# A change to a kernel

A Trainium2 kernel in raw Bass. Each change is traced through the code before it is run; then its result is given, and at the end why.

## The inputs

From the reference program:

~~~python
kernel_name = 'mk_flamingo_gated_d1_seqx_r4_c88f54'
~~~

The reference program's inputs, by name, type and shape:

~~~text
x: float32 [32, 112, 256]
ctx_1024: float32 [32, 375, 256]
g_xattn: float32 [1]
g_ffn: float32 [1]
L0_xattn_Wq: float32 [256, 256]
L0_xattn_bq: float32 [256]
L0_xattn_Wk: float32 [256, 256]
L0_xattn_bk: float32 [256]
L0_xattn_Wv: float32 [256, 256]
L0_xattn_bv: float32 [256]
L0_xattn_Wo: float32 [256, 256]
L0_xattn_bo: float32 [256]
L0_xattn_w1: float32 [64, 3]
L0_xattn_b1: float32 [64]
L0_xattn_w2: float32 [64, 64]
L0_xattn_b2: float32 [64]
L0_xattn_w3: float32 [1, 64]
L0_xattn_b3: float32 [1]
L0_ffn_w_gate: float32 [1024, 256]
L0_ffn_w_up: float32 [1024, 256]
L0_ffn_w_down: float32 [256, 1024]
~~~

## The kernel

This version passes the check below. Parts that the changes do not touch are left out, as marked.

~~~python
import math
from contextlib import ExitStack
import concourse.bass as bass
from concourse import mybir
F32 = mybir.dt.float32
BF16 = mybir.dt.bfloat16
ALU = mybir.AluOpType
ACT = mybir.ActivationFunctionType
AX = mybir.AxisListType
B, SQ, SK, D = 32, 112, 375, 256
H, DK = 16, 16
P = 128
C = D // P
# ... lines 14 to 19 left out
F = 1024
FC = F // P
# ... lines 22 to 37 left out
K_AHEAD = 2
Q_AHEAD = 2
V_LAG = 2
BACK = 26
O_LAG = 4
P_LAG = 5
LN_GROUPS = [(0, 1), (1, 4), (4, 10)]
HOMED = 4
LN2 = math.log(2.0)
TILES = B * SQ // P
GROUP = 2
# ... lines 49 to 58 stand in the diff
def gated_block(nc, x_d, ctx_d, cst, out_d):
    qbounce = nc.dram_tensor("qbounce", (KRING, PARTS, DK * H, SQ), BF16).ap()
    x2_d = nc.dram_tensor("x2_dram", (B, SQ, D), F32).ap()
    x2_rows = x2_d.rearrange("b s d -> (b s) d")
    out_rows = out_d.rearrange("b s d -> (b s) d")
    es = ExitStack()
    with es:
        def sb(name, shape, dt=F32):
            return es.enter_context(nc.sbuf_tensor(name, shape, dt))
        def ps(name, shape, dt=F32):
            return es.enter_context(nc.psum_tensor(name, shape, dt))
        def sem(name):
            return es.enter_context(nc.semaphore(name))
        wq, wk, wv, wo = (sb(f"w{n}_sb", [P, C, D]) for n in "qkvo")
        bq, bk = sb("bq_sb", [P, C]), sb("bk_sb", [P, C])
        bv, bo = sb("bv_sb", [P, D]), sb("bo_sb", [P, D])
# ... lines 75 to 78 left out
        ident, identb = sb("ident_sb", [P, P]), sb("identb_sb", [P, P], BF16)
# ... lines 80 to 83 left out
        xn, xnt = sb("xn", [SQ, D]), sb("xnt", [P, C, SQ])
# ... lines 85 to 104 left out
        rl, on, onn, ong = sb("rl", [SQ, H]), sb("on", [SQ, D]), sb("onn", [SQ, D]), sb("ong", [SQ, D])
        ot = sb("ot", [P, C, SQ])
        xa, xm, x2 = sb("xa", [SQ, 2, D]), sb("xm", [SQ, 2, D]), sb("x2", [SQ, 2, D])
        xt = sb("xt", [P, 2, D])
# ... lines 109 to 112 left out
        def x_row(b):
            return x_in_pt[:, b * D:(b + 1) * D]
        FW = D * F // P
# ... lines 116 to 121 left out
        st2, mv2 = sb("st2", [P, TILES, 6]), sb("mv2", [P, TILES, 2])
        rstd2, vpe2, less_half = sb("rstd2", [P, TILES]), vpe, sb("less_half", [P, 1])
        xmax, xsc, xinv = sb("xmax", [P, TILES]), sb("xsc", [P, TILES]), sb("xinv", [P, TILES])
        xneg = xinv
        gsc, usc = sb("gsc", [P, TILES]), sb("usc", [P, TILES])
        hmax, hrec, hinv, ysc = sb("hmax", [P, TILES]), sb("hrec", [P, TILES]), sb("hinv", [P, TILES]), sb("ysc", [P, TILES])
        xl = ctxt[:, 2:4].rearrange("p i c k -> p (i c k)")[:, 0:2 * GROUP * D].rearrange("p (i g d) -> p i g d", i=2, g=GROUP)
        fxn = ex[:, :, :].rearrange("p a k -> p (a k)")[:, 0:2 * GROUP * D].rearrange("p (i g d) -> p i g d", i=2, g=GROUP)
        fxq = qp[:, :, :, :, :].rearrange("p i r c q -> p (i r c q)")[:, 0:2 * GROUP * D].rearrange("p (i g d) -> p i g d", i=2, g=GROUP)
# ... lines 131 to 133 left out
        room_at = [0]
        def roomy(ring, elements, bf16=False):
            first = room_at[0]
            each = elements // 2 if bf16 else elements
            room_at[0] = first + ring * each
            view = room.ap().bitcast(BF16) if bf16 else room.ap()
            scale = 2 if bf16 else 1
            return [view[:, scale * (first + i * each):scale * (first + (i + 1) * each)] for i in range(ring)]
        sg, hhf = roomy(2, F), roomy(HHRING, F + FLOOR)
        hh = [v[:, 0:F] for v in hhf]
# ... lines 144 to 150 stand in the diff
            return [slice(0, F // 2), slice(F // 2, F)] if n == TILES - 1 else [slice(0, F)]
        def step_of(n):
            return n // GROUP if n < TILES - GROUP else n - (TILES - GROUP) // GROUP
        def in_step(j):
# ... lines 155 to 160 stand in the diff
        def need(k):
            return (P * k + P - 1) // SQ
        def xqt(k):
            slot = k % (GROUP * TAILED)
            home, at = (in_kp, slot) if slot < 17 else (in_kf, slot - 17) if slot < EARLY_TILES else (in_ctx, slot - EARLY_TILES)
            return home[:, at * D:(at + 1) * D].rearrange("p (c r) -> p c r", c=C)
        p_s = [ps(f"p_s{i}", [P, 2, 512]) for i in range(2)]
        p_t = [ps(f"p_t{i}", [P, 512]) for i in range(2)]
        p_o = ps("p_o", [P, 512])
        p_m = ps("p_m", [P, 512])
        RIDE, RIDE_H, RIDE_G = SK, H // 4 * SQ, H // 4 * SQ + 2 * H
        ride = [p_s[i][:, :, RIDE:RIDE + SQ] for i in range(2)]
# ... lines 173 to 181 left out
        tail_ride = p_s[0][:, 1, 0:C * SQ].rearrange("p (c q) -> p c q", c=C)
        p_g, p_u = p_s[0], p_s[1]
        p_y = [p_o, p_m]
        def st_home(r, i):
            return p_s[1][:, i, :] if r + BACK >= TAIL and r % 2 == 1 else p_t[i][:, :]
        def ride_of(t, m5):
            return last_ride if m5 == B - 1 else tail_ride if t >= TAIL else ride[t % 2]
        def p_xq(i):
            home = p_s[0].ap().bitcast(BF16).rearrange("p b k -> p (b k)") if i < EARLY_GROUPS else p_t[1].ap().bitcast(BF16)
            return home[:, 0:GROUP * D].rearrange("p (g c r) -> p g c r", g=GROUP, c=C)
# ... lines 192 to 209 left out
        s_qd = sem("s_q_in_dram")
        s_s, s_max, s_e1, s_bn = sem("s_scores"), sem("s_max"), sem("s_exp1"), sem("s_bn")
        s_mp, s_mpx, s_mt, s_mtc, s_mrow = sem("s_m_split"), sem("s_m_chain"), sem("s_m_transposed"), sem("s_m_copied"), sem("s_m_rows")
        s_feat, s_fx, s_fr = sem("s_feats"), sem("s_feat_chain"), sem("s_feat_recip")
        s_h1, s_g1, s_h2, s_g2, s_h3, s_lt, s_ltx, s_c = (sem(f"s_mlp_{i}") for i in ("h1", "g1", "h2", "g2", "h3", "logt", "clip", "c"))
        s_st, s_e2, s_pv, s_oc = sem("s_scores_t"), sem("s_exp2"), sem("s_pv"), sem("s_o_copied")
        s_ob, s_rl, s_on, s_onx, s_ong = (sem(f"s_o_{i}") for i in ("back", "recip", "normed", "guard_chain", "guarded"))
        s_ott, s_otc, s_op, s_xb, s_x2 = sem("s_ot"), sem("s_ot_copied"), sem("s_o_projected"), sem("s_xb"), sem("s_x2")
        s_wl = [sem(f"s_f_weights{i}") for i in range(3)]
        s_gfl, s_abs, s_tot, s_tn, s_scl, s_fw = (sem(f"s_f_{i}") for i in (
# ... lines 220 to 238 stand in the diff
        WRAW_AT, ABS_AT, TOT_AT, VA_AT = (6, 1, 3), ((13, 14), (9, 10), (11, 12)), 15, (20, 25, 26)
# ... lines 240 to 245 stand in the diff
        FIRST_STACK, X2_AT = -10, -8
        REST_VAR, REST_SQRT, REST_RSTD = 6 * SLOTS + 6, 6 * SLOTS + 7, 7 * SLOTS + 1
        def ln_group(x):
            return next(i for i, (first, end) in enumerate(LN_GROUPS) if first <= x < end)
        def pair_at(t, lag):
            j, off = divmod(t - PAIR_AT - lag, 3)
            return j if off == 0 and 0 <= j < PAIRS else None
        def count(per_batch, n, extra=0):
            return per_batch * n + extra
        def ring_count(per_use, n, ring):
            return per_use * (n // ring + 1)
# ... lines 257 to 282 left out
        def pair_of(n):
            return n % 2 == 0 and 2 <= n <= B
        def roomy_row(n):
            return pair_of(n) and n < B
        def queries_at(n):
            return 0 if roomy_row(n - 1) else 1
        def turned(t):
            n, p = divmod(t, SLOTS)
            x = n + 1 + Q_AHEAD if p == 7 and pair_of(n) else n + Q_AHEAD if p == 0 and not pair_of(n - 1) else B
            return x if 0 <= x < B else None
# ... lines 293 to 299 stand in the diff
            return SLOTS * n + 5 if n > B - 2 else SLOTS * (n + n % 2) + 7
        def stat_load_slot(b):
            return SLOTS * (b + P_LAG + 1) + 6 if b + P_LAG + 2 > B - 2 else SLOTS * (b + P_LAG + 2)
        def group_at(t, lag):
            i, odd = divmod(t - X_AT - lag, 2)
            return i if odd == 0 and 0 <= i < TAILED else None
        def timeline(slot, tile):
            for t in range(-SLOTS * K_AHEAD, SLOTS * (B + P_LAG + 1) + 7):
                slot(t)
                if t in BETWEEN:
                    tile(BETWEEN[t])
            for s in range(len(BETWEEN), TILES + Y_LAG + 3):
# ... lines 312 to 314 left out
        def _(sp):
# ... lines 316 to 321 left out
            def load_x(i):
                first, end = LN_GROUPS[i]
                sp.dma_start(x_in_pt[:, first * D:end * D].rearrange("s (b d) -> s b d", d=D), x_d[first:end].rearrange("b s d -> s b d")).then_inc(s_xs[i], 16)
# ... lines 325 to 342 left out
                    dst = kst[0][i * DK:(i + 1) * DK].rearrange("d (h c) k -> d h c k", c=C)[:, :, 0, 0:SK]
                    sp.dma_start(dst, kp[:, 0, 0, part, :]).then_inc(s_kst[0], 16)
            def stack_k(f, c):
                sp.wait_ge(s_kp2, count(2, f, c + 1))
                for i, part in enumerate(K_STACK):
                    dst = kst[f % KRING][i * DK:(i + 1) * DK].rearrange("d (h c) k -> d h c k", c=C)[:, :, c, 0:SK]
                    sp.dma_start(dst, kp[:, f % 2, c, part, :]).then_inc(s_kst[f % KRING], 16)
            def bounce_q(f):
                sp.wait_ge(s_qp2, count(1, f, 1))
                sp.dma_start(qbounce[f % KRING].rearrange("r (p c) q -> p r (c q)", c=C),
# ... lines 353 to 359 stand in the diff
            def slot(t):
                n, p = divmod(t, SLOTS)
                f = n + 2
                if p == 1 and 0 <= n and n + 3 < B:
                    if n + 3 >= CRING:
                        sp.wait_ge(s_vmm, count(3, n + 3 - CRING, 3))
                    load_ctx(n + 3)
                if p == 3 and 0 <= n - 1 < B:
                    b = n - 1
                    sp.wait_ge(s_mtc, count(1, b, 1))
# ... lines 370 to 407 left out
                for k in range(TILES):
                    if t == stat_load_slot(need(k)):
                        sp.wait_ge(s_x2d[need(k) % 2], ring_count(16, need(k), 2))
                        if k >= 2:
                            sp.wait_ge(s_bn2, count(1, k - 2, 1))
                        else:
                            sp.wait_ge(s_pbn, PAIRS)
                        sp.dma_start(xt[:, k % 2, :], x2_rows[P * k:P * (k + 1)]).then_inc(s_xl2[k % 2], 16)
                i = group_at(t, -3)
                if i is not None:
                    if i == 0:
                        sp.wait_ge(s_vmm, count(3, 27, 3))
# ... lines 420 to 448 stand in the diff
            pool.wait_ge(s_prp, PRP_ONES)
            nc.gpsimd.memset(stacks[0:MROW + PARTS, :, :, SK:SKP].rearrange("p i h k -> p (i h) k"), 0.0).then_inc(s_prp, 1)
            pool.wait_ge(s_prp, PRP_ONES + 1)
            nc.gpsimd.memset(room[MROW:MROW + PARTS, 0:H * SKP // 2], TWO_ONES).then_inc(s_prp, 1)
# ... lines 453 to 459 stand in the diff
                    pool.wait_ge(s_kp2, 2)
                if b >= 2:
                    pool.wait_ge(s_kst[(b - 2) % KRING], ring_count(192, b - 2, KRING))
                hi, mid, lo = (kp[:, b % 2, c, i] for i in range(PARTS))
                done = count(6, b, 3 * c) if b == 0 else count(6, b, 3 * c - 3)
                nc.gpsimd.tensor_scalar(hi, kf[:, c], 1.0, 0.0, ALU.mult, ALU.add).then_inc(s_kx, 1)
                pool.wait_ge(s_kx, done + 1)
                nc.gpsimd.tensor_tensor(kf[:, c], kf[:, c], hi, ALU.subtract).then_inc(s_kx, 1)
                pool.wait_ge(s_kx, done + 2)
                nc.gpsimd.tensor_scalar(mid, kf[:, c], 1.0, 0.0, ALU.mult, ALU.add).then_inc(s_kx, 1)
                pool.wait_ge(s_kx, done + 3)
                nc.gpsimd.tensor_tensor(lo, kf[:, c], mid, ALU.subtract).then_inc(s_kp2, 1)
            def split_q(b):
# ... lines 473 to 477 left out
                nc.gpsimd.tensor_scalar(hi, qf[:, :, :], 1.0, 0.0, ALU.mult, ALU.add).then_inc(s_qx, 1)
# ... lines 479 to 482 left out
                nc.gpsimd.tensor_scalar(mid, qf[:, :, :], 1.0, 0.0, ALU.mult, ALU.add).then_inc(s_qx, 1)
# ... lines 484 to 486 left out
            def slot(t):
                n, p = divmod(t, SLOTS)
                m, m5 = n - O_LAG, n - P_LAG
                if p == 0 and 0 <= n - 1 < B:
# ... lines 491 to 495 left out
                    nc.gpsimd.tensor_scalar(nmp[:, 0], src, 1.0, 0.0, ALU.mult, ALU.add).then_inc(s_mpx, 1)
# ... lines 497 to 499 left out
                    nc.gpsimd.tensor_scalar(nmp[:, 1], nmr[:, :], 1.0, 0.0, ALU.mult, ALU.add).then_inc(s_mpx, 1)
# ... lines 501 to 510 left out
                if p == 1 and 0 <= m5 < B:
# ... lines 512 to 515 left out
                    pool.wait_ge(s_xm[m5 % 2], ring_count(16, m5, 2))
                    nc.gpsimd.tensor_tensor(xm[:, m5 % 2, :], xm[:, m5 % 2, :], bo[0:SQ, :], ALU.add).then_inc(s_xb, 1)
                if p == 3 and 0 < n + Q_AHEAD < B:
                    split_q(n + Q_AHEAD)
                if p == 2 and pair_of(n):
# ... lines 521 to 530 left out
                    nc.gpsimd.tensor_scalar(fe[:, :], me, even / odd, 0.0, ALU.mult, ALU.add).then_inc(s_fx, 1)
                    nc.gpsimd.tensor_tensor(fb[:, :], me, mo, ALU.subtract).then_inc(s_fx, 1)
                    upto(1)
                    nc.gpsimd.tensor_tensor(fa[:, :], fe[:, :], mo, ALU.add).then_inc(s_fx, 1)
                    upto(3)
                    nc.gpsimd.tensor_scalar(fe[:, :], fb[:, :], even * odd / SK, 0.0, ALU.mult, ALU.add).then_inc(s_fx, 1)
                    nc.gpsimd.tensor_tensor(fc[:, :], ve, vo, ALU.add).then_inc(s_fx, 1)
                    nc.gpsimd.tensor_tensor(prod[:, :, :], sumq[:, t0:t0 + 2, :], sumk[:, t0:t0 + 2, :], ALU.mult).then_inc(s_fx, 1)
                    upto(4)
                    nc.gpsimd.tensor_tensor(fe[:, :], fe[:, :], fb[:, :], ALU.mult).then_inc(s_fx, 1)
                    upto(6)
                    nc.gpsimd.tensor_tensor(prodm[:, :, :, :], prod[:, :, :].unsqueeze(2).to_broadcast([P, 2, HG, C]),
                                            hmask[:, :].unsqueeze(1).unsqueeze(3).to_broadcast([P, 2, HG, C]), ALU.mult).then_inc(s_fx, 1)
                    upto(7)
                    nc.gpsimd.tensor_tensor(fc[:, :], fc[:, :], fe[:, :], ALU.add).then_inc(s_fx, 1)
                if p == 4 and pair_of(n):
                    j = n // 2
                    pool.wait_ge(s_fr, j)
                    nc.gpsimd.tensor_tensor(fd[:, :], fa[:, :], fa[:, :], ALU.mult).then_inc(s_feat, 1)
                    pool.wait_ge(s_feat, 2 * j - 1)
                    pool.wait_ge(s_fx, 9 * j)
                    nc.gpsimd.tensor_tensor(fd[:, :], fd[:, :], fc[:, :], ALU.mult).then_inc(s_feat, 1)
                if (p == 5 and n >= 0 or t == X2_AT) and 1 < n + 3 < B:
# ... lines 554 to 556 left out
                    if x >= HOMED:
                        pool.wait_ge(s_xa[x % 2], ring_count(16, x - HOMED, 2))
                    nc.gpsimd.tensor_scalar(xn[:, :], xa[:, x % 2, :] if x >= HOMED else x_row(x), mv[:, x, 0:1], rstd[:, x:x + 1], ALU.subtract, ALU.mult).then_inc(s_xn, 1)
                if p == 4 and 0 <= n + K_AHEAD < B:
                    split_k(n + K_AHEAD, 0)
                if p == 7 and 0 <= m < B:
# ... lines 563 to 568 left out
                    nc.gpsimd.tensor_tensor(ong[:, :], onn[:, :], on[:, :], ALU.add).then_inc(s_ong, 1)
                if t == 13:
                    pool.wait_ge(s_w, 16 * WEIGHTS)
                    pool.wait_ge(s_pra, 1)
                    nc.gpsimd.tensor_scalar(bo[:, :], bo[:, :], tg[:, 0:1], 0.0, ALU.mult, ALU.add).then_inc(s_smallw, 1)
                    for j, s in enumerate((1.0 / (SQ * SK), -1.0 / SQ, 1.0 / (SQ * (SK - 1.0) * (SK // 2) ** 2))):
                        nc.gpsimd.tensor_scalar(w1b[:, j], w1b[:, j], s, 0.0, ALU.mult, ALU.add).then_inc(s_smallw, 1)
                for h in range(2):
                    if t == SCALE_AT[0][h]:
                        pool.wait_ge(s_tn, TN_SCALE)
                        nc.gpsimd.tensor_scalar(wraw[0][:, in_half(h)], wraw[0][:, in_half(h)], wscale[:, 0:1], ROUND, ALU.mult, ALU.add).then_inc(s_sc0, 1)
                if t == UNCLIPPED_AT[2][1]:
                    pool.wait_ge(s_scl, 4)
                    nc.gpsimd.tensor_scalar(wq8[2][:, in_half(1)], wraw[2][:, in_half(1)], 1.0, -ROUND, ALU.mult, ALU.add).then_inc(s_raw2, 1)
# ... lines 583 to 592 left out
                    pool.wait_ge(s_raw, 5)
                    pool.wait_ge(s_raw2, 1)
                    nc.gpsimd.tensor_scalar(wq8[i][:, in_half(h)], wq8[i][:, in_half(h)], 1.0, -1.0, ALU.min, ALU.max).then_inc(s_fw, 1)
                i = group_at(t, 2)
                if i is not None:
                    quant_group(i)
                i = group_at(t, -1)
                if i is not None:
                    centre_group(i)
                if t == POW_AT:
                    inverse_roots(0, EARLY_TILES, 0)
# ... lines 604 to 622 stand in the diff
                pool.wait_ge(s_gr, count(1, i, 1))
                if i == 0:
                    pool.wait_ge(s_qd, 16 * B)
                if i >= 2:
                    pool.wait_ge(s_gt, count(1, i - 2, 1))
                nc.gpsimd.tensor_scalar(fxq[:, i % 2], fxn[:, i % 2], 1.0, -ROUND, ALU.mult, ALU.add).then_inc(s_gq, 1)
# ... lines 629 to 635 stand in the diff
                    if n == in_step(j)[0]:
                        first, end = n, n + len(in_step(j))
                        pool.wait_ge(s_hmx, end)
                        if j == 0:
                            pool.wait_ge(s_tn, TN_TGD)
                        nc.gpsimd.tensor_scalar(ysc[:, first:end], hmax[:, first:end], tgd[:, 0:1], 1.0 / 127.0, ALU.mult, ALU.mult).then_inc(s_ysc, 1)
                    k = n + 1
                    if on_pool(k):
                        pool.wait_ge(s_hinv, count(1, step_of(k), 1))
                        if k >= HRING:
                            pool.wait_ge(s_hq, count(1, k - HRING, 1))
                        nc.gpsimd.tensor_scalar(hr[k % HRING], hh[k % HHRING], hinv[:, k:k + 1], ROUND, ALU.mult, ALU.add).then_inc(s_hrp, 1)
                    pool.wait_ge(*rounded(n))
                    if n >= HRING:
                        pool.wait_ge(s_ht[n % HRING], ring_count(16, n - HRING, HRING))
                    half = halves(n)[0]
                    nc.gpsimd.tensor_scalar(hq[n % HRING][:, half], hr[n % HRING][:, half], 1.0, -ROUND, ALU.mult, ALU.add).then_inc(s_hq, 1)
# ... lines 653 to 662 stand in the diff
                    inverse_roots(EARLY_TILES, TILES, 1)
                if s in LATE_AT:
                    centre_group(LATE_AT[s])
            timeline(slot, tile)
        @block.vector
        def _(dve):
            steps = [0]
            def chain(ins, done, at):
                steps[0] += 1
                ins.then_inc(done, 1)
                dve.wait_ge(done, at)
            def ln_stats(i):
# ... lines 675 to 682 left out
                chain(nc.vector.tensor_scalar(vpe[0:SQ, first:end], mv[:, first:end, 1], EPS, None, ALU.add), s_ln, count(4, i, 3))
# ... lines 684 to 689 left out
            nc.vector.tensor_scalar(xn[:, :], x_row(0), mv[:, 0, 0:1], rstd[:, 0:1], ALU.subtract, ALU.mult).then_inc(s_xn, 1)
            dve.wait_ge(s_wq, 32)
            chain(nc.vector.tensor_scalar(wq[:, :, :], wq[:, :, :], 0.25, None, ALU.mult), s_pre, 1)
            chain(nc.vector.tensor_scalar(bq[:, :], bq[:, :], 0.25, None, ALU.mult), s_pre, WQ)
# ... lines 694 to 708 left out
            def setup(t):
# ... lines 710 to 714 left out
                if t == -14:
# ... lines 716 to 719 left out
                    nc.vector.tensor_scalar(xn[:, :], x_row(1), mv[:, 1, 0:1], rstd[:, 1:2], ALU.subtract, ALU.mult).then_inc(s_xn, 1)
                if t == -6:
                    dve.wait_ge(s_k, 16)
                    chain(nc.vector.tensor_copy(identb[:, :], ident[:, :]), s_pre, IDB)
                j = pair_at(t, PAIR_BN - PAIR_AT)
                if j is not None:
                    b = LN_REST + 2 * j
                    dve.wait_ge(s_xp[j % len(passing)], ring_count(16, j, len(passing)))
# ... lines 728 to 737 left out
                if t == REST_VAR:
                    dve.wait_ge(s_pag, PAIRS)
                    nc.vector.tensor_scalar(vpe[0:SQ, LN_REST:B], mv[:, LN_REST:B, 1], EPS, None, ALU.add).then_inc(s_ln, 1)
# ... lines 741 to 743 left out
            def slot(t):
                n, p = divmod(t, SLOTS)
                m, m5 = n - O_LAG, n - P_LAG
                def copy_v(b, ch):
# ... lines 748 to 752 left out
                    nc.vector.tensor_tensor(va[b % VRING][0:KEYS[ch], ch, :, 0:DK], p_m[0:KEYS[ch], 0:D].rearrange("k (h d) -> k h d", d=DK),
                                            bv[0:KEYS[ch], :].rearrange("k (h d) -> k h d", d=DK), ALU.add).then_inc(s_vc, 1)
# ... lines 755 to 761 left out
                if p == queries_at(n) + 1 and 0 <= n + Q_AHEAD < B:
# ... lines 763 to 766 left out
                    nc.vector.tensor_tensor(qf[:, :, :], p_m[:, 0:C * SQ].rearrange("p (c q) -> p c q", c=C),
                                            bq[:, :].unsqueeze(2).to_broadcast([P, C, SQ]), ALU.add).then_inc(s_qc, 1)
                    dve.wait_ge(s_qc, count(1, b, 1))
                    nc.vector.tensor_reduce(sumq[:, b % SRING, :], qf[:, :, :], axis=AX.X, op=ALU.add).then_inc(s_qs, 1)
                if p == 4 and 0 <= m5 < B:
                    dve.wait_ge(s_op, count(1, m5, 1))
                    dve.wait_ge(s_xb, count(1, m5, 1))
                    if m5 >= 2:
                        dve.wait_ge(s_x2d[m5 % 2], ring_count(16, m5 - 2, 2))
                    nc.vector.scalar_tensor_tensor(out=x2[:, m5 % 2, :], in0=p_m[0:SQ, 0:D], scalar=tg[0:SQ, 0:1], in1=xm[:, m5 % 2, :],
                                                   op0=ALU.mult, op1=ALU.add).then_inc(s_x2, 1)
                if p == 6 and 0 <= m < B:
# ... lines 779 to 784 left out
                    nc.vector.tensor_tensor(on[:, :].rearrange("q (h d) -> q h d", d=DK), ob[:, :, 0:DK],
                                            rl[:, :].unsqueeze(2).to_broadcast([SQ, H, DK]), ALU.mult).then_inc(s_on, 1)
# ... lines 787 to 809 left out
                if 0 <= t < SLOTS * B:
                    nc.vector.tensor_reduce(nm[:, n % RING, 2 * p:2 * p + 2], p_s[t % 2][0:SQ, :, 0:SK], axis=AX.X, op=ALU.max,
                                            negate=True).then_inc(s_max, 1)
                now = [k for k in range(TILES) if t == stat_slot(need(k))]
                for k in now:
                    dve.wait_ge(s_xl2[k % 2], ring_count(16, k, 2))
# ... lines 816 to 818 left out
                for k in now:
                    dve.wait_ge(s_bn2, k + 1)
                    nc.vector.bn_aggr(mv2[:, k], st2[:, k]).then_inc(s_ag, 1)
                setup(t)
                if t == TOT_AT:
                    dve.wait_ge(s_tot, 1)
                    nc.vector.tensor_scalar(wtot[:, :], p_t[0][:, 0:3], 1.0 / (D * F), None, ALU.mult).then_inc(s_tn, 1)
# ... lines 826 to 830 left out
                    nc.vector.tensor_tensor(tgd[:, :], tgf[:, :], wtot[:, 2:3], ALU.mult).then_inc(s_tn, 1)
# ... lines 832 to 840 left out
                    rows_scale(0, EARLY_TILES, 0)
            def rows_var(first, end, j):
                dve.wait_ge(s_ag, end)
                nc.vector.tensor_scalar(vpe2[:, first:end], mv2[:, first:end, 1], EPS, None, ALU.add).then_inc(s_ln2, 1)
            def rows_scale(first, end, j):
                dve.wait_ge(s_pw2, j + 1)
                dve.wait_ge(s_gx, count(3, end // GROUP))
                nc.vector.tensor_tensor(rstd2[:, first:end], rstd2[:, first:end], xsc[:, first:end], ALU.mult).then_inc(s_ln2, 1)
                dve.wait_ge(s_ln2, count(2, j, 2))
                nc.vector.tensor_scalar(gsc[:, first:end], rstd2[:, first:end], wtot[:, 0:1], None, ALU.mult).then_inc(s_gs, 1)
# ... lines 851 to 857 stand in the diff
                dve.wait_ge(s_gx, count(3, i, 2))
                nc.vector.reciprocal(xinv[:, of], xsc[:, of]).then_inc(s_gx, 1)
                if i < TAILED:
                    dve.wait_ge(s_gx, count(3, i, 3))
                    for g in range(GROUP):
                        k = GROUP * i + g
                        last = nc.vector.tensor_scalar(fxn[:, i % 2, g], fxn[:, i % 2, g], xinv[:, k:k + 1], ROUND, ALU.mult, ALU.add)
                    last.then_inc(s_gr, 1)
            def copy_group(i):
                dve.wait_ge(s_gt, count(1, i, 1))
                if i == EARLY_GROUPS:
                    dve.wait_ge(s_vmm, 3 * B)
                if i == 0:
                    dve.wait_ge(s_kp2, count(2, B - 1, 2))
                    for b in (B - 2, B - 1):
                        dve.wait_ge(s_kst[b % KRING], ring_count(192, b, KRING))
# ... lines 874 to 879 left out
            def tile(s):
                if s == LATE_POW_AT:
                    rows_var(EARLY_TILES, TILES, 1)
                if s == RSTD_LATE:
                    rows_scale(EARLY_TILES, TILES, 1)
                if s - 6 in LATE_AT:
                    copy_group(LATE_AT[s - 6])
                n = s
                if 0 <= n < TILES:
                    dve.wait_ge(s_sg, count(1, n, 1))
                    dve.wait_ge(s_u, count(1, n, 1))
                    dve.wait_ge(s_gs, 4 if n >= EARLY_TILES else 2)
                    if n >= HHRING:
                        dve.wait_ge(*rounded(n - HHRING))
                    nc.vector.scalar_tensor_tensor(out=hh[n % HHRING].rearrange("p (b k) -> p b k", b=2), in0=p_u[:, :, :], scalar=usc[:, n:n + 1],
# ... lines 895 to 901 stand in the diff
                        first, end = in_step(j)[0], n + 1
                        dve.wait_ge(s_hmx, count(1, n, 1))
                        nc.vector.reciprocal(hrec[:, first:end], hmax[:, first:end]).then_inc(s_hrec, 1)
                if s - 1 in LATE_AT:
                    x_group(LATE_AT[s - 1])
                n = s - Y_LAG - 1
# ... lines 908 to 918 stand in the diff
                    half = halves(n)[1]
# ... lines 920 to 925 stand in the diff
            def load_w(dst, name, done):
                act.dma_start(dst[:, :, :], cst[name].rearrange("(c p) o -> p c o", p=P)).then_inc(done, 16)
            def load(dst, name, done):
                act.dma_start(dst[:, :], cst[name]).then_inc(done, 16)
            def root(first, end):
                nc.scalar.activation(sdev[0:SQ, first:end], vpe[0:SQ, first:end], ACT.Sqrt).then_inc(s_lnq, 1)
            def stack_first():
                act.wait_ge(s_prp, PRP_ONES + 1)
                for i, part in sorted(enumerate(K_STACK), key=lambda s: s[1]):
                    if i == part:
# ... lines 936 to 946 left out
            def slot(t):
# ... lines 948 to 1009 left out
                if p == 2 and 0 <= n - 1 < B:
# ... lines 1011 to 1014 left out
                    nc.scalar.copy(nmt[:, :], t_m).then_inc(s_mtc, 1)
                if p == 4 and 0 <= m < B:
# ... lines 1017 to 1019 left out
                    nc.scalar.copy(oa[:, :, :], o_acc).then_inc(s_oc, 1)
# ... lines 1021 to 1034 left out
                if 0 <= t - 1 < SLOTS * B:
# ... lines 1036 to 1039 left out
                    for i in range(2):
                        h = 2 * pe_ + i
                        nc.scalar.activation(ex[0:SQ, 2 * ((t - 1) % 2) + i, :], p_s[(t - 1) % 2][0:SQ, i, 0:SK], ACT.Exp,
# ... lines 1043 to 1074 left out
            def tile(s):
                n = s - Y_LAG - 1
                if 0 <= n < TILES - ON_DVE:
                    act.wait_ge(s_y, count(1, n, 1))
                    act.wait_ge(s_ysc, count(1, step_of(n), 1))
                    if n >= 2:
                        act.wait_ge(s_yo, count(1, n - 2, 1))
                    nc.scalar.activation(ty[n % 2], p_y[n % 2][:, 0:D], ACT.Copy, scale=ysc[:, n:n + 1]).then_inc(s_yc, 1)
                n = s
                if 0 <= n < TILES:
                    act.wait_ge(s_g, count(1, n, 1))
                    act.wait_ge(s_gs, 4 if n >= EARLY_TILES else 2)
                    if n >= 2:
                        act.wait_ge(s_h, count(1, n - 2, 1))
                    nc.scalar.activation(sg[n % 2].rearrange("p (b k) -> p b k", b=2), p_g[:, :, :], ACT.Silu, scale=gsc[:, n:n + 1]).then_inc(s_sg, 1)
                n = s - 2
                if 0 <= n < TILES and n == in_step(step_of(n))[0]:
                    j, end = step_of(n), n + len(in_step(step_of(n)))
                    act.wait_ge(s_hrec, count(1, j, 1))
                    nc.scalar.activation(hinv[:, n:end], hrec[:, n:end], ACT.Copy, scale=127.0).then_inc(s_hinv, 1)
                if 0 <= n < TILES and not on_pool(n):
                    act.wait_ge(s_hinv, count(1, step_of(n), 1))
                    if n >= HRING:
# ... lines 1098 to 1103 stand in the diff
        @block.tensor
        def _(pe):
            pe.wait_ge(s_prp, PRP_ONES)
            for _ in range(12):
                nc.tensor.matmul(p_t[0][:, 0:P], ones, ones, start=True, stop=True)
            def take(piece, n):
                free = before(piece, n)
                if free is not None:
                    pe.wait_ge(*free)
            def first_key(f, c):
                if f == 0 and c == 0:
# ... lines 1115 to 1122 left out
            def slot(t):
# ... lines 1124 to 1140 left out
                if 0 <= t < SLOTS * B and p == 0:
                    pe.wait_ge(s_kst[n % KRING], ring_count(192, n, KRING))
                    pe.wait_ge(s_qst[n % KRING], ring_count(48, n, KRING))
                for i in range(2):
# ... lines 1145 to 1155 left out
                    if 0 <= t < SLOTS * B:
                        h = 2 * p + i
                        scores = mm(p_s[t % 2][0:SQ, i, 0:SK], qst[n % KRING][0:STACK, h, :], kst[n % KRING][0:STACK, h, 0:SK], start=True, stop=True)
# ... lines 1159 to 1204 left out
                if p == 1 and 0 <= n - 1 < B:
# ... lines 1206 to 1210 left out
                    nc.tensor.transpose(t_m, nmp[:, :, :].rearrange("q r h -> q (r h)"), identb[0:SQ, 0:SQ]).then_inc(s_mt, 1)
# ... lines 1212 to 1223 left out
                def value(ch, v, row):
# ... lines 1225 to 1227 left out
                    for k in range(C):
                        last = mm(p_m[0:KEYS[ch], 0:D], ctxt[:, v % CRING, k, ch * KR:ch * KR + KEYS[ch]], wv[:, k, :], start=(k == 0), stop=(k == C - 1))
# ... lines 1230 to 1232 left out
                if p == 3 and active("OP", n):
                    take("OP", n)
                    pe.wait_ge(s_otc, count(1, m5, 1))
                    for k in range(C):
                        last = mm(p_m[0:SQ, 0:D], ot[:, k, :], wo[:, k, :], start=(k == 0), stop=(k == C - 1))
# ... lines 1238 to 1240 left out
                if p in (2, 4) and f >= FIRST and active("K0", n):
                    c = (p - 2) // 2
                    take(f"K{c}", n)
                    if c == 0:
                        pe.wait_ge(s_ctx[f % CRING], ring_count(16, f, CRING))
# ... lines 1246 to 1290 left out
            def transpose_group(i):
# ... lines 1292 to 1294 left out
                for g in range(GROUP):
                    for c in range(C):
                        last = nc.tensor.transpose(p_xq(i)[:, g, c, :], fxq[:, i % 2, g, c * P:(c + 1) * P], identb[:, :])
                last.then_inc(s_gt, 1)
            def product(dst, wm, n):
                for hf in range(2):
                    for k in range(C):
                        last = nc.tensor.matmul(dst[:, hf, :], xqt(n)[:, k, :], wq8[wm][:, k * F + hf * 512:k * F + (hf + 1) * 512],
                                                start=(k == 0), stop=(k == C - 1))
                return last
            def tile(s):
                n = s
                if 0 <= n < TILES:
# ... lines 1308 to 1311 left out
                        pe.wait_ge(s_fw, 6)
                    else:
                        pe.wait_ge(s_sg, count(1, n))
                    product(p_g, 0, n).then_inc(s_g, 1)
                n = s
                if 0 <= n < TILES:
                    if n == 0:
                        pe.wait_ge(s_e2, 2 * SLOTS * B)
                    else:
                        pe.wait_ge(s_h, count(1, n))
# ... lines 1322 to 1328 stand in the diff
                        pe.wait_ge(s_x2, B)
                    else:
                        pe.wait_ge(s_yo if n - 2 >= TILES - ON_DVE else s_yc, count(1, n - 2, 1))
# ... lines 1332 to 1337 stand in the diff
                    for _ in range(IDLE[s]):
                        nc.tensor.matmul(p_u[:, 0, :], identb[:, :], wq8[0][:, 0:512], start=True, stop=True)
                if s - 5 in LATE_AT:
                    if LATE_AT[s - 5] == TAILED:
                        pe.wait_ge(s_otc, B)
                    transpose_group(LATE_AT[s - 5])
            timeline(slot, tile)
def kernel(x, ctx_1024, g_xattn, g_ffn, L0_xattn_Wq, L0_xattn_bq, L0_xattn_Wk, L0_xattn_bk, L0_xattn_Wv, L0_xattn_bv,
           L0_xattn_Wo, L0_xattn_bo, L0_xattn_w1, L0_xattn_b1, L0_xattn_w2, L0_xattn_b2, L0_xattn_w3, L0_xattn_b3,
           L0_ffn_w_gate, L0_ffn_w_up, L0_ffn_w_down):
# ... lines 1348 to 1353 left out
    def by_tile(w):
        w = np.asarray(w)
        return w.reshape(HG, C, DK, -1).transpose(1, 2, 0, 3).reshape(D, -1)
# ... lines 1357 to 1372 left out
    out = nc.dram_tensor("out_dram", (B, SQ, D), F32, kind="ExternalOutput").ap()
    gated_block(nc, aps.pop("x"), aps.pop("ctxt"), aps, out)
    return run(nc, [arrays], core_ids=[0]).results[0]["out_dram"]
~~~

## The check

Each version is built for the chip and then run in the instruction-level simulator with its race detector on. The run must end, and the outputs must be finite and agree with the reference within bounds. A version can fail by a data race, a semaphore race, a deadlock, NaN or inf, wrong values, a read of memory that it has not written, or a refusal by the build. The simulator fills memory that was never written with NaN and refuses most reads of bytes that still belong to an earlier tile. The race detector takes semaphore waits and drains, with what follows from them, as order. Queue order serves between TensorE's matmuls and transposes, except in the row-tile case below; on another engine it does not order a compute instruction's write after an earlier compute instruction's read, whatever the distance. It also counts as data races, when nothing orders them, two engines on one PSUM bank and 32-partition quadrant, reads included; two matmuls from different row tiles of one tiling mode into one bank and quadrant; and two Pool instructions in which different Q7 cores both read or both write the same 16 partitions, the cores being counted from each operand's start partition. A wait on an engine's compute instruction covers its earlier compute instructions. Most reads of SBUF or PSUM bytes last written under another tensor's name are refused, padding included.

## Change 1, to the kernel above

~~~diff
--- before.py
+++ after.py
@@ -49,10 +49,12 @@
 EARLY_TILES = 22
 EARLY_GROUPS = EARLY_TILES // GROUP
 TAILED = EARLY_GROUPS + 1
-HRING, XRING, X_LAG, T_LAG, Y_LAG, YRING = 4, 8, 2, 3, 6, 4
+HRING, XRING, X_LAG, T_LAG, Y_LAG = 4, 12, 0, 3, 6
+TURNED_ON_PE = 2
+FLIGHTS = 6
 HHRING = 4
 FLOOR = 8
-ON_DVE = 7
+ON_DVE = 6
 XSC_MIN = 1e-5 * math.sqrt(EPS)
 GROUPS = TILES // GROUP
 TAIL = SLOTS * B + 2
@@ -144,7 +146,7 @@
         floors = room[:, 2 * F:2 * F + HHRING * (F + FLOOR)].rearrange("p (i k) -> p i k", i=HHRING)[:, :, F:F + FLOOR]
         hr = roomy(HRING, F)
         hq, hqt = roomy(HRING, F, True), roomy(HRING, F, True)
-        ty, yo, xr = roomy(2, D), roomy(YRING, D), roomy(XRING, D)
+        ty, xr = roomy(2, D), roomy(XRING, D)
         def in_half(h):
             return slice(h * FW // 2, (h + 1) * FW // 2)
         def halves(n):
@@ -155,6 +157,10 @@
             return [n for n in range(TILES) if step_of(n) == j]
         def on_pool(n):
             return n % 4 == 3 and n < TILES - ON_DVE
+        def on_pe(n):
+            return n >= TILES - TURNED_ON_PE
+        def turned_half(n, h):
+            return p_s[n % 2].ap().bitcast(BF16)[:, h, 0:F // 2]
         def rounded(n):
             mine = len([k for k in range(n + 1) if on_pool(k) == on_pool(n)])
             return (s_hrp if on_pool(n) else s_hr), mine
@@ -220,19 +226,19 @@
             "gate_loaded", "abs_sums", "total", "totals_chain", "scaled", "levels"))
         s_xl2 = [sem(f"s_f_stat_tile{i}") for i in range(2)]
         s_sc0, s_raw, s_raw2, s_smallw = sem("s_f_scaled_by_pool"), sem("s_f_unclipped"), sem("s_f_unclipped_by_pool"), sem("s_setup_weights")
-        s_neg, s_cen = sem("s_f_means_negated"), sem("s_f_x_centred")
+        s_cen = sem("s_f_x_centred")
         s_bn2, s_ln2, s_pw2 = sem("s_f_bn"), sem("s_f_ln"), sem("s_f_inverse_roots")
-        s_exponent = sem("s_f_exponent")
         s_gl = [sem(f"s_f_x_group{i}") for i in range(2)]
         s_ag, s_gx, s_gr, s_gq, s_gt, s_gc, s_gs = (sem(f"s_f_x_{i}") for i in ("means", "chain", "rounded", "quant", "transposed", "copied", "scales"))
         s_g, s_u, s_sg, s_h, s_hmx, s_hrec, s_hinv, s_hr, s_hq = (sem(f"s_f_{i}") for i in (
             "gated", "up", "silu", "h", "hmax", "hrecip", "hinverse", "hround", "hquant"))
-        s_hrp, s_floor = sem("s_f_hround_by_pool"), sem("s_f_floors")
+        s_hrp, s_fill = sem("s_f_hround_by_pool"), sem("s_f_constants")
         s_ht = [sem(f"s_f_ht{i}") for i in range(HRING)]
-        s_hd = sem("s_f_last_clip")
+        s_hd = sem("s_f_last_clip_then_turned_copied")
         s_y, s_ysc, s_yc, s_yo = (sem(f"s_f_{i}") for i in ("down", "yscale", "y_scaled", "y"))
-        s_xr = [sem(f"s_f_residual{i}") for i in range(XRING)]
-        s_out = [sem(f"s_f_out{i}") for i in range(YRING)]
+        s_xr = [sem(f"s_f_residual{i}") for i in range(FLIGHTS)]
+        s_out = [sem(f"s_f_out{i}") for i in range(FLIGHTS)]
+        s_tp, s_tpa = sem("s_f_turned_by_pe"), sem("s_f_turned_copied_by_act")
         WEIGHTS = 11
         PRP_ONES, PRP_ROWS, PRP_LN2, PRP_VA = 1, 3, 4, 4 + VRING
         WQ, IDB, TGBO, W1B = 2, 3, 1, 4
@@ -240,6 +246,7 @@
         SCALE_AT, UNCLIPPED_AT, CLIP_ROWS = ((17, 19), (16, 17), (20, 21)), ((25, 26), (18, 19), (24, 24)), 6
         PAIR_AT, PAIR_BN, PAIR_AGGR, ROWS_AT = 2, 10, 11, 9
         TN_TOT, TN_SCALE, TN_TGD = 2, 3, 4
+        FILL_EXPONENT, FILL_FLOORS = 1, 2
         LN_DONE = 4 * len(LN_GROUPS)
         LN_VPE, LN_ALL = LN_DONE + 1, LN_DONE + 2
         LN_AT, LN_SQRT_AT, LN_RSTD_AT = (None, -16, -6), (None, -13, -4), (None, None, -4)
@@ -293,7 +300,7 @@
         BETWEEN = {SLOTS * (B + 3) + 4: 0, SLOTS * (B + 3) + 6: 1, SLOTS * (B + 3) + 7: 2, SLOTS * (B + 4) + 1: 3, SLOTS * (B + 4) + 2: 4, SLOTS * (B + 4) + 5: 5, SLOTS * (B + 5) + 4: 6, SLOTS * (B + 6) + 4: 7}
         X_AT, LATE_POW_AT = TAIL, 9
         VAR_AT, POW_AT, RSTD_AT, RSTD_LATE = SLOTS * B + 6, SLOTS * B + 7, SLOTS * (B + 3) + 2, 18
-        IDLE = {TILES: 2, TILES + 3: 1}
+        IDLE = {TILES: 2}
         LATE_AT = {10: TAILED, 13: TAILED + 1}
         def stat_slot(b):
             n = b + P_LAG + 2
@@ -353,7 +360,7 @@
                              qp[:, f % 2].rearrange("p r c q -> p r (c q)")).then_inc(s_qd, 16)
             def load_group(i):
                 if i >= 2:
-                    sp.wait_ge(s_cen, count(1, i - 2, 1))
+                    sp.wait_ge(s_cen, count(2, i - 2, 2))
                 for g in range(GROUP):
                     k = GROUP * i + g
                     sp.dma_start(xl[:, i % 2, g, :], x2_rows[P * k:P * (k + 1)]).then_inc(s_gl[i % 2], 16)
@@ -420,29 +427,31 @@
                     load_group(i)
             def tile(s):
                 n = s - T_LAG
-                if 0 <= n < TILES:
+                if 0 <= n < TILES and not on_pe(n):
                     sp.wait_ge(s_hq, count(1, n, 1))
-                    if n == TILES - 1:
-                        sp.wait_ge(s_hd, 1)
                     if n >= HRING:
                         sp.wait_ge(s_y, count(1, n - HRING, 1))
                     sp.dma_start_transpose(hqt[n % HRING].rearrange("p (k r) -> p k r", k=FC), hq[n % HRING]).then_inc(s_ht[n % HRING], 16)
                 n = s - Y_LAG - 2
                 if 0 <= n < TILES:
                     sp.wait_ge(s_yo, count(1, n, 1))
-                    sp.dma_start(out_rows[P * n:P * (n + 1)], yo[n % YRING]).then_inc(s_out[n % YRING], 16)
+                    if n >= FLIGHTS:
+                        sp.wait_ge(s_out[n % FLIGHTS], ring_count(16, n - FLIGHTS, FLIGHTS))
+                    sp.dma_start(out_rows[P * n:P * (n + 1)], xr[n % XRING]).then_inc(s_out[n % FLIGHTS], 16)
                 n = s - X_LAG
                 if 0 <= n < TILES:
                     if n == 0:
                         sp.wait_ge(s_st, 2 * SLOTS * B)
                     if n >= XRING:
-                        sp.wait_ge(s_yo, count(1, n - XRING, 1))
-                    sp.dma_start(xr[n % XRING], x2_rows[P * n:P * (n + 1)]).then_inc(s_xr[n % XRING], 16)
+                        sp.wait_ge(s_out[n % FLIGHTS], ring_count(16, n - XRING, FLIGHTS))
+                    if n >= FLIGHTS:
+                        sp.wait_ge(s_xr[n % FLIGHTS], ring_count(16, n - FLIGHTS, FLIGHTS))
+                    sp.dma_start(xr[n % XRING], x2_rows[P * n:P * (n + 1)]).then_inc(s_xr[n % FLIGHTS], 16)
                 if s + 1 in LATE_AT:
                     load_group(LATE_AT[s + 1])
             timeline(slot, tile)
-            for i in range(YRING):
-                sp.wait_ge(s_out[i], 16 * (TILES // YRING))
+            for i in range(FLIGHTS):
+                sp.wait_ge(s_out[i], 16 * len(range(i, TILES, FLIGHTS)))
         @block.gpsimd
         def _(pool):
             nc.gpsimd.memset(ones, 1.0).then_inc(s_prp, 1)
@@ -453,7 +462,7 @@
             pool.wait_ge(s_prp, PRP_ROWS)
             nc.gpsimd.memset(ln2[:, :], LN2).then_inc(s_prp, 1)
             pool.wait_ge(s_prp, PRP_LN2)
-            nc.gpsimd.memset(less_half[:, :], -0.5).then_inc(s_exponent, 1)
+            nc.gpsimd.memset(less_half[:, :], -0.5).then_inc(s_fill, 1)
             def split_k(b, c):
                 pool.wait_ge(s_kc, count(2, b, c + 1))
                 if b == 1 and c == 0:
@@ -604,19 +613,19 @@
             def centre_group(i):
                 of = slice(GROUP * i, GROUP * (i + 1))
                 pool.wait_ge(s_ag, GROUP * (i + 1))
-                nc.gpsimd.tensor_scalar(xneg[:, of], mv2[:, of, 0], -1.0, 0.0, ALU.mult, ALU.add).then_inc(s_neg, 1)
+                nc.gpsimd.tensor_scalar(xneg[:, of], mv2[:, of, 0], -1.0, 0.0, ALU.mult, ALU.add).then_inc(s_cen, 1)
                 pool.wait_ge(s_gl[i % 2], ring_count(16 * GROUP, i, 2))
                 if i == 0:
                     pool.wait_ge(s_bn, SLOTS * B)
                 if i >= 2:
                     pool.wait_ge(s_gq, count(1, i - 2, 1))
-                pool.wait_ge(s_neg, count(1, i, 1))
+                pool.wait_ge(s_cen, count(2, i, 1))
                 for g in range(GROUP):
                     k = GROUP * i + g
                     last = nc.gpsimd.tensor_scalar(fxn[:, i % 2, g], xl[:, i % 2, g], xneg[:, k:k + 1], 1.0, ALU.add, ALU.mult)
                 last.then_inc(s_cen, 1)
             def inverse_roots(first, end, j):
-                pool.wait_ge(s_exponent, 1)
+                pool.wait_ge(s_fill, FILL_EXPONENT)
                 pool.wait_ge(s_ln2, count(2, j, 1))
                 nc.gpsimd.tensor_tensor(rstd2[:, first:end], vpe2[:, first:end], less_half[:, 0:1].to_broadcast([P, end - first]), ALU.pow).then_inc(s_pw2, 1)
             def quant_group(i):
@@ -629,7 +638,7 @@
             def tile(s):
                 if s == 0:
                     pool.wait_ge(s_e2, 2 * SLOTS * B)
-                    nc.gpsimd.memset(floors, 1e-5).then_inc(s_floor, 1)
+                    nc.gpsimd.memset(floors, 1e-5).then_inc(s_fill, 1)
                 n = s - 2
                 if 0 <= n < TILES:
                     j = step_of(n)
@@ -653,10 +662,8 @@
                 n = s - Y_LAG - 1
                 if 0 <= n < TILES - ON_DVE:
                     pool.wait_ge(s_yc, count(1, n, 1))
-                    pool.wait_ge(s_xr[n % XRING], ring_count(16, n, XRING))
-                    if n >= YRING:
-                        pool.wait_ge(s_out[n % YRING], ring_count(16, n - YRING, YRING))
-                    nc.gpsimd.tensor_tensor(yo[n % YRING], ty[n % 2], xr[n % XRING], ALU.add).then_inc(s_yo, 1)
+                    pool.wait_ge(s_xr[n % FLIGHTS], ring_count(16, n, FLIGHTS))
+                    nc.gpsimd.tensor_tensor(xr[n % XRING], ty[n % 2], xr[n % XRING], ALU.add).then_inc(s_yo, 1)
                 if s - 3 in LATE_AT:
                     quant_group(LATE_AT[s - 3])
                 if s == LATE_POW_AT:
@@ -851,7 +858,7 @@
                 nc.vector.tensor_scalar(usc[:, first:end], rstd2[:, first:end], wtot[:, 1:2], None, ALU.mult).then_inc(s_gs, 1)
             def x_group(i):
                 of = slice(GROUP * i, GROUP * (i + 1))
-                dve.wait_ge(s_cen, count(1, i, 1))
+                dve.wait_ge(s_cen, count(2, i, 2))
                 nc.vector.tensor_reduce(xmax[:, of], fxn[:, i % 2], axis=AX.X, op=ALU.max, apply_absolute_value=True).then_inc(s_gx, 1)
                 dve.wait_ge(s_gx, count(3, i, 1))
                 nc.vector.tensor_scalar(xsc[:, of], xmax[:, of], XSC_MIN, 1.0 / 127.0, ALU.max, ALU.mult).then_inc(s_gx, 1)
@@ -895,7 +902,7 @@
                                                    in1=sg[n % 2].rearrange("p (b k) -> p b k", b=2), op0=ALU.mult, op1=ALU.mult).then_inc(s_h, 1)
                     dve.wait_ge(s_h, count(1, n, 1))
                     if n == 0:
-                        dve.wait_ge(s_floor, 1)
+                        dve.wait_ge(s_fill, FILL_FLOORS)
                     nc.vector.tensor_reduce(hmax[:, n:n + 1], hhf[n % HHRING][:, 0:F + 1], axis=AX.X, op=ALU.max, apply_absolute_value=True).then_inc(s_hmx, 1)
                     j = step_of(n)
                     if n == in_step(j)[-1]:
@@ -908,11 +915,10 @@
                 if TILES - ON_DVE <= n < TILES:
                     dve.wait_ge(s_y, count(1, n, 1))
                     dve.wait_ge(s_ysc, count(1, step_of(n), 1))
-                    dve.wait_ge(s_xr[n % XRING], ring_count(16, n, XRING))
-                    dve.wait_ge(s_out[n % YRING], ring_count(16, n - YRING, YRING))
+                    dve.wait_ge(s_xr[n % FLIGHTS], ring_count(16, n, FLIGHTS))
                     if n == TILES - ON_DVE:
                         dve.wait_ge(s_yo, count(1, n))
-                    nc.vector.scalar_tensor_tensor(out=yo[n % YRING], in0=p_y[n % 2][:, 0:D], scalar=ysc[:, n:n + 1],
+                    nc.vector.scalar_tensor_tensor(out=xr[n % XRING], in0=p_y[n % 2][:, 0:D], scalar=ysc[:, n:n + 1],
                                                    in1=xr[n % XRING], op0=ALU.mult, op1=ALU.add).then_inc(s_yo, 1)
                 n = s - 2
                 if n == TILES - 1:
@@ -920,6 +926,11 @@
                     dve.wait_ge(s_hr, rounded(n)[1] + 1)
                     dve.wait_ge(s_ht[n % HRING], ring_count(16, n - HRING, HRING))
                     nc.vector.tensor_scalar(hq[n % HRING][:, half], hr[n % HRING][:, half], 1.0, -ROUND, ALU.mult, ALU.add).then_inc(s_hd, 1)
+                n = s - T_LAG
+                if 0 <= n < TILES and on_pe(n):
+                    dve.wait_ge(s_tp, count(1, n - (TILES - TURNED_ON_PE), 1))
+                    dve.wait_ge(s_y, count(1, n - HRING, 1))
+                    nc.vector.tensor_copy(hqt[n % HRING][:, F // 2:F], turned_half(n, 1)).then_inc(s_hd, 1)
             timeline(slot, tile)
         @block.scalar
         def _(act):
@@ -1098,6 +1109,11 @@
                         act.wait_ge(s_hq, count(1, n - HRING, 1))
                     for half in halves(n):
                         nc.scalar.activation(hr[n % HRING][:, half], hh[n % HHRING][:, half], ACT.Copy, scale=hinv[:, n:n + 1], bias=ROUND).then_inc(s_hr, 1)
+                n = s - T_LAG
+                if 0 <= n < TILES and on_pe(n):
+                    act.wait_ge(s_tp, count(1, n - (TILES - TURNED_ON_PE), 1))
+                    act.wait_ge(s_y, count(1, n - HRING, 1))
+                    nc.scalar.copy(hqt[n % HRING][:, 0:F // 2], turned_half(n, 0)).then_inc(s_tpa, 1)
                 if s - 2 in LATE_AT:
                     round_group(LATE_AT[s - 2])
             timeline(slot, tile)
@@ -1322,7 +1338,11 @@
                     product(p_u, 1, n).then_inc(s_u, 1)
                 n = s - Y_LAG
                 if 0 <= n < TILES:
-                    pe.wait_ge(s_ht[n % HRING], ring_count(16, n, HRING))
+                    if on_pe(n):
+                        pe.wait_ge(s_tpa, count(1, n - (TILES - TURNED_ON_PE), 1))
+                        pe.wait_ge(s_hd, count(1, n - (TILES - TURNED_ON_PE), 2))
+                    else:
+                        pe.wait_ge(s_ht[n % HRING], ring_count(16, n, HRING))
                     if n == 0:
                         pe.wait_ge(s_oc, B)
                     elif n == 1:
@@ -1332,6 +1352,16 @@
                     for k in range(FC):
                         last = nc.tensor.matmul(p_y[n % 2][:, 0:D], hqt[n % HRING][:, k * P:(k + 1) * P], wq8[2][:, k * D:(k + 1) * D], start=(k == 0), stop=(k == FC - 1))
                     last.then_inc(s_y, 1)
+                n = s - T_LAG
+                if 0 <= n < TILES and on_pe(n):
+                    pe.wait_ge(s_sg, TILES)
+                    pe.wait_ge(s_h, TILES)
+                    pe.wait_ge(s_hq, count(1, n, 1))
+                    for k in range(FC):
+                        if n == TILES - 1 and k == FC // 2:
+                            pe.wait_ge(s_hd, 1)
+                        last = nc.tensor.transpose(turned_half(n, 2 * k // FC)[:, k % (FC // 2) * P:(k % (FC // 2) + 1) * P], hq[n % HRING][:, k * P:(k + 1) * P], identb[:, :])
+                    last.then_inc(s_tp, 1)
                 if s in IDLE:
                     if s == TILES:
                         pe.wait_ge(s_h, TILES)
~~~

### Trace

1. The diff, hunk by hunk.
- Constants: XRING 8 to 12, X_LAG 2 to 0, ON_DVE 7 to 6, YRING gone, TURNED_ON_PE=2 and FLIGHTS=6 new.
- `room`: `yo` removed, `xr` has 12 slots.
- `on_pe` and `turned_half` new; `turned_half` views `p_s[n % 2]` as bf16.
- Semaphores: s_neg folded into s_cen; s_exponent and s_floor into s_fill; s_xr and s_out have 6 each; s_tp and s_tpa new. FILL_* constants added.
- IDLE loses TILES+3.
- SP: load_group count, no DMA transpose for on_pe tiles, output from `xr`, new reload waits, new final waits.
- Pool: fill and centre counts, add in place in `xr`.
- DVE: x_group count, floors wait, add in place, copy of turned half 1.
- ACT: copy of turned half 0.
- PE: waits before the down product, eight transposes per on_pe tile.

2. Space and semaphore totals. Before: ty 2 + yo 4 + xr 8 = 14 D. After: 2 + 12 = 14 D, so `room` is the same size. Semaphores before: neg, exponent, floor, 8 and 4 = 15. After: fill, 6, 6, tp, tpa = 15. No growth.

3. Does `xr` reach bytes of `room` still in use? The earlier pieces take 2048+4128+4096+2048+2048+512 = 14880 fp32 columns, so `xr` covers 14880 to 17952. The former `yo` columns are now written by DMA from s=0. The first load still waits `s_st, 2 * SLOTS * B`, after all score products that read kst and qst. The overlay is declared in left-out lines; the printed wait covers PE's reads of the stacks, and the DMAs into them were waited for by PE first. With SLOTS=8 (two heads per slot, H=16), the last s_st product is near slot SLOTS*B+25 and tile 0 comes at SLOTS*B+28, so SP's earlier wait closes no cycle.

4. Is x2 in DRAM by the earlier load? Tile n now loads at s=n. Tiles 0..7 need batches up to (128*7+127)//112 = 9, loaded at slot SLOTS*35+4 or later. SP has by then waited s_x2d in stat loads for much later batches. Tile 27 needs batches 30 and 31; their waits stand at SLOTS*36+6 and SLOTS*37+6, before s=7 at SLOTS*38+4. Tiles from 8 on follow. Closed by `sp.wait_ge(s_x2d[need(k) % 2], ...)`.

5. Ring of `xr`. Load 12 goes to slot 0 and waits s_out[0] >= ring_count(16,0,6)=16: output 0, issued at s=8, is finished. Load 18 goes to slot 6 and waits s_out[0] >= 32: outputs 0 and 6, while output 12 is issued only at s=20. Load 27 goes to slot 3 and waits s_out[3] >= 16*(15//6+1)=48: outputs 3, 9, 15. Output n waits s_yo n+1, so the adder that read and wrote the slot precedes its reload. Every wait concerns a DMA issued in an earlier tile step, so SP does not block itself.

6. Can two DMAs in flight share a semaphore? Load n waits load n-6 on s_xr[n%6]; output n waits output n-6 on s_out[n%6]. One flight per semaphore, which avoids the mixed partial increments the Trainium skill's DMA page warns of. Final waits: 5 outputs for i=0..3 and 4 for i=4,5, total 28. Exact.

7. In-place adds. Pool handles n=0..21 after s_yc and s_xr; it reads and writes identical addresses. DVE handles 22..27. For n=22 it waits s_xr[4] >= 64 (loads 4, 10, 16, 22) and s_yo >= 22, after Pool's last. The removed s_out waits guarded only `yo`; step 5 guards the new slots. PE's down 23 waits s_yc 22 (ACT now does tile 21), and down 24 waits s_yo 23. `on_pool` picks 3,7,11,15,19 under either bound, so the rounding counts stay.

8. Merged counters. Group i raises s_cen to 2i+1 by the negation, and 2i+2 by the last subtraction. Pool waits 2i+1, DVE 2i+2, SP 2(i-2)+2. All increments come from Pool in program order and groups run 0..13 in order. Can the next negation satisfy DVE's wait early? It would carry 2i+3, after the subtraction. s_fill is 1 after `less_half` and 2 after floors; Pool waits 1 in inverse_roots at POW_AT, before the second increment, and DVE waits 2 at n=0. Both hold.

9. The turned tiles, 26 and 27. `turned_half(26, h)` is p_s[0] bank h, `turned_half(27, h)` is p_s[1] bank h; each takes 512 bf16 = 1024 bytes of a 2 KiB bank. For k=0..3, `2*k//FC`=0; for 4..7 it is 1; offsets are 0,128,256,384. Output, input and identb are bf16. The transpose writes aligned pairs, even runs, unit step, the safe form per the Trainium skill's PSUM page. out[p, k*128+r] = hq[r, k*128+p] is the layout of the `"p (k r) -> p k r"` view, so values match.

10. Who else uses p_s? p_g is read by ACT's Silu, p_u by DVE's product. PE waits s_sg 28 and s_h 28, so all reads are finished. The idle matmuls into p_u at s=28 precede on PE; the s=31 idle, which could have hit turned tile 27 in p_s[1], is gone. At s=30 PE writes p_s[1] while ACT and DVE may still read p_s[0]: other banks. ACT reads bank h=0 and DVE h=1 of each, never the same bank, both after s_tp on the last transpose.

11. Sources. hq 26 is complete at s_hq 27. For tile 27 Pool writes half 0 (s_hq 28) and DVE half 1 (s_hd 1). PE waits s_hq 28 first, and s_hd 1 before k=4. DVE order is clip 27 then copy 26 at s=29 (s_hd 1, 2), copy 27 at s=30 (3). Down 26 waits s_tpa 1 and s_hd 2, down 27 waits 2 and 3. Counts agree.

12. Destination hqt[2] and hqt[3]: both copiers wait s_y 23 and 24, the down products 22 and 23, whose PE waits on s_ht also order the earlier DMA writes. hq slot reuse by 26 and 27 waits s_ht 96 for tiles 22 and 23: six transposes each (2..22, 3..23). No wait expects an s_ht from 26 or 27.

13. Is there a cycle at s=29? PE: down 23 (s_yc 22 from ACT s=28), then transposes 26 needing Pool's hq 26 from s=28. DVE: add 22, clip 27 (needs ACT rounding 27, which stands before ACT's own wait on s_tp), copy 26 (s_tp 1). At s=30 PE's down 24 needs s_yo 23 from DVE's add 22, before that copy; transposes 27 need Pool's s=29 work and clip 27. None waits on something behind itself.

14. Weighing: every count and every reuse closes. The riskiest access is the PE transpose into p_s[n % 2], closed by `pe.wait_ge(s_sg, TILES)` and `pe.wait_ge(s_h, TILES)`; next is the in-place `xr` reload, closed by the s_out wait on n - XRING. What remains is the left-out overlay of `room`. The forecast is a pass.

Verdict before the run: it passes the check (chance of passing: 88 in 100).

### Result

The version passed the check. It also gave the right result on a Trainium2 chip.

## Why change 1 passed

A near version failed with a data race:

~~~text
PsumBankConflict: PSUM bank conflict (core 0): DVE READ(p_s0) and the earlier Activation READ(p_s0) both use PSUM bank 0, partitions 0-31, and nothing orders them: the earlier instruction is Activation instruction #1357 and engine DVE is only synchronized with Activation instructions through #1356.
Prior Instruction I-9994 : ACT TensorCopy wait:S[s_f_down]>=23 out=[dt.bfloat16@kst_set+26688:[[36864, 128], [1, 512]]] in=[dt.bfloat16@p_s0_set:[[2048, 128], [1, 512]]]  update:S[s_f_turned_copied_by_act]++1
[cut]
~~~

From that version to this one:

~~~diff
--- before.py
+++ after.py
@@ -160,6 +160,6 @@
         def on_pe(n):
             return n >= TILES - TURNED_ON_PE
-        def turned_bank(n):
-            return p_s[0].ap().bitcast(BF16).rearrange("p b k -> p (b k)")[:, n % 2 * F:(n % 2 + 1) * F]
+        def turned_half(n, h):
+            return p_s[n % 2].ap().bitcast(BF16)[:, h, 0:F // 2]
         def rounded(n):
             mine = len([k for k in range(n + 1) if on_pool(k) == on_pool(n)])
@@ -931,5 +931,5 @@
                     dve.wait_ge(s_tp, count(1, n - (TILES - TURNED_ON_PE), 1))
                     dve.wait_ge(s_y, count(1, n - HRING, 1))
-                    nc.vector.tensor_copy(hqt[n % HRING][:, F // 2:F], turned_bank(n)[:, F // 2:F]).then_inc(s_hd, 1)
+                    nc.vector.tensor_copy(hqt[n % HRING][:, F // 2:F], turned_half(n, 1)).then_inc(s_hd, 1)
             timeline(slot, tile)
         @block.scalar
@@ -1114,5 +1114,5 @@
                     act.wait_ge(s_tp, count(1, n - (TILES - TURNED_ON_PE), 1))
                     act.wait_ge(s_y, count(1, n - HRING, 1))
-                    nc.scalar.copy(hqt[n % HRING][:, 0:F // 2], turned_bank(n)[:, 0:F // 2]).then_inc(s_tpa, 1)
+                    nc.scalar.copy(hqt[n % HRING][:, 0:F // 2], turned_half(n, 0)).then_inc(s_tpa, 1)
                 if s - 2 in LATE_AT:
                     round_group(LATE_AT[s - 2])
@@ -1356,9 +1356,10 @@
                 if 0 <= n < TILES and on_pe(n):
                     pe.wait_ge(s_sg, TILES)
+                    pe.wait_ge(s_h, TILES)
                     pe.wait_ge(s_hq, count(1, n, 1))
                     for k in range(FC):
                         if n == TILES - 1 and k == FC // 2:
                             pe.wait_ge(s_hd, 1)
-                        last = nc.tensor.transpose(turned_bank(n)[:, k * P:(k + 1) * P], hq[n % HRING][:, k * P:(k + 1) * P], identb[:, :])
+                        last = nc.tensor.transpose(turned_half(n, 2 * k // FC)[:, k % (FC // 2) * P:(k % (FC // 2) + 1) * P], hq[n % HRING][:, k * P:(k + 1) * P], identb[:, :])
                     last.then_inc(s_tp, 1)
                 if s in IDLE:
~~~

The easiest place to break was the evacuation of the turned tiles: for each one, ACT copies half 0 and DVE copies half 1, both released by the same `s_tp` value, with nothing ordering the two copies.

The rule comes from the Trainium skill's PSUM page and from the message: two engines may not use one bank and quadrant at once, reads included and disjoint columns included.

In the near version `turned_bank(n)` put a whole tile, 1024 bf16 = 2048 bytes, into one bank of `p_s[0]`. The message names DVE and Activation reads of `p_s0`, bank 0. The ACT copy waits `s_f_down` >= 23, which is `count(1, n - HRING, 1)` for n = 26. Its output offset, 26688 bf16, is 24640 + 2048: slot 2 of `hqt`, again tile 26.

This version keeps it right with `return p_s[n % 2].ap().bitcast(BF16)[:, h, 0:F // 2]`: ACT reads bank 0 and DVE bank 1 of the pair, 1024 bytes each.

Tile 27 thereby moves into `p_s[1]`, which is `p_u`, read by DVE's product. `pe.wait_ge(s_h, TILES)` orders those reads before the transposes; the same wait already stands in PE's idle step at `s == TILES`, one step before tile 26 is turned, so here the new one repeats it. This layout without that wait: not run.

The trace in hindsight. Step 10 decided it: "ACT reads bank h=0 and DVE h=1 of each, never the same bank", which is exactly the near version's fault, closed. Step 9 supplied the bank map it needs. The recounts hold: `xr` covers 14880 to 17952, load 27 waits for 48, the final waits cover 28 outputs, and `s_hd` reaches 2 and 3. Step 3 rested on the left-out overlay of `room`, and its SLOTS=8 was inferred. The simulator pass settles that doubt for the checker, and the right result on the chip agrees.

To carry over. When a change splits the evacuation of one PSUM result between ACT and DVE without ordering them, compute the bank of each half in bytes. Disjoint columns of one bank still collide, and a half moved to another bank needs waits for that bank's earlier readers.
